# A change to a kernel

A Trainium2 kernel in Tile. Each change is traced through the code before it is run; then its result is given, and at the end why.

## The inputs

From the reference program:

~~~python
kernel_name = 'mk_macaron_d2_jaxref_r4_e44e8f'
~~~

The reference program's inputs, by name, type and shape:

~~~text
L0_attn_x: float32 [2, 2048, 256]
L0_attn_Wq: float32 [256, 256]
L0_attn_Wk: float32 [256, 256]
L0_attn_Wv: float32 [256, 256]
L0_attn_Wff: float32 [256, 256]
L0_attn_bff: float32 [256]
L0_ffn_gate_w: float32 [6, 256]
L0_ffn_gate_b: float32 [6]
L0_ffn_ew1: float32 [6, 256, 256]
L0_ffn_ew2: float32 [6, 256, 256]
L0_ffn_ew3: float32 [6, 256, 256]
L0_ffn_fc1: float32 [256, 256]
L0_ffn_fc2: float32 [256, 256]
L0_ffn_fc3: float32 [256, 256]
L1_attn_w_q: float32 [256, 256]
L1_attn_w_k: float32 [256, 256]
L1_attn_w_v: float32 [256, 256]
L1_attn_w_o: float32 [256, 256]
L1_attn_rel_emb: float32 [65, 16]
L1_ffn_wf: float32 [256, 256]
L1_ffn_uf: float32 [256, 256]
L1_ffn_bf: float32 [256]
L1_ffn_wi: float32 [256, 256]
L1_ffn_ui: float32 [256, 256]
L1_ffn_bi: float32 [256]
L1_ffn_wc: float32 [256, 256]
L1_ffn_uc: float32 [256, 256]
L1_ffn_bc: float32 [256]
L1_ffn_wo: float32 [256, 256]
L1_ffn_uo: float32 [256, 256]
L1_ffn_bo: float32 [256]
L1_ffn_in_c: float32 [256]
~~~

## The kernel

This version passes the check below. Parts that the changes do not touch are left out, as marked.

~~~python
from contextlib import ExitStack
import concourse.bass as bass
import concourse.tile as tile
from concourse import mybir
from concourse.bass import ds, ts
from concourse.bass_types import dram_disjoint_views
from concourse.masks import make_identity
from concourse._compat import with_exitstack
F32 = mybir.dt.float32
AF = mybir.ActivationFunctionType
ALU = mybir.AluOpType
AX = mybir.AxisListType
PSUM = bass.MemoryType.PSUM
DRAM = bass.MemoryType.DRAM
P = 128
B = 2
S = 2048
D = 256
H = 16
DH = 16
NT = B * S
NC = NT // P
TB = 512
NTB = NT // TB
CPB = TB // P
SB = S // TB
NKB = S // P
NE = 6
NF = NE + 1
G = 4
J = 4
# ... lines 32 to 34 left out
MASKED = -1e30
EPS = 1e-5
@with_exitstack
def macaron_kernel(ctx: ExitStack, tc: tile.TileContext, t: dict, out: bass.AP):
    nc = tc.nc
    const = ctx.enter_context(tc.tile_pool(name="const", bufs=1))
    ident = const.tile([P, P], F32, name="ident")
# ... lines 42 to 55 stand in the diff
    def bank():
        return psum.tile([P, TB], F32, name="s")
    def tokens_slot():
        return slots.tile([P, CPB, D], F32, name="b")
    def features_slot():
        return slots.tile([P, 2, TB], F32, name="b")
    def pool(stack, name, bufs=1, side=None):
        return stack.enter_context(
            tc.tile_pool(name=name, bufs=bufs, side=side, reuse_waits="tile")
        )
    class Norm:
        def __init__(self):
            self.mv, self.rstd, self.xn, self.xnT = {}, {}, {}, {}
        def stat(self, b, c):
            if c == 0:
                self.mv[b] = small.tile([P, CPB, 2], F32, name="mv", bufs=NTB)
# ... lines 72 to 74 left out
        def root(self, b):
            ve = small.tile([P, CPB], F32, name="ve")
            nc.gpsimd.tensor_scalar_add(ve, self.mv[b][:, :, 1], EPS)
            self.rstd[b] = small.tile([P, CPB], F32, name="rstd", bufs=NTB)
# ... lines 79 to 83 left out
        def normal(self, b, engine, dst=None):
            self.xn[b] = tokens_slot() if dst is None else dst
            mv, rstd = self.mv.pop(b), self.rstd.pop(b)
            for c in range(CPB):
                engine.tensor_scalar(
                    self.xn[b][:, c, :], x[:, b * CPB + c, :], mv[:, c, 0:1],
                    rstd[:, c : c + 1], ALU.subtract, ALU.mult,
                )
        def turn(self, b):
            self.xnT[b] = features_slot()
            for kc in range(2):
                pt = bank()
                for c in range(CPB):
                    nc.tensor.transpose(pt[:, ts(c, P)], self.xn[b][:, c, ts(kc, P)], ident)
                nc.scalar.copy(self.xnT[b][:, kc, :], pt)
    def load(pool, name, src=None):
        src = t[name] if src is None else src
        w = pool.tile(list(src.shape), F32, name=name)
        nc.sync.dma_start(out=w, in_=src)
# ... lines 103 to 108 stand in the diff
                ps, lhsT=w[:, kc, cols], rhs=rhs[:, kc, :],
                start=start and kc == 0, stop=stop and kc == 1,
            )
    ENGINES = {mybir.EngineType.PE, mybir.EngineType.Activation, mybir.EngineType.DVE}
    HB = NTB // 2
    HC = NC // 2
    NST = 2 * HC + NE - 1
    EW = 3 * D
    dram0 = ctx.enter_context(tc.tile_pool(name="dram0", bufs=1, space=DRAM))
# ... lines 118 to 120 left out
    def moe(w, ws, gate_w, gate_b, rev, tri, iota, z, behind, last, gathered):
        with ExitStack() as s:
            keep = pool(s, "moe_keep")
            sm = pool(s, "moe_sm")
            wk = pool(s, "moe_wk", 3)
            ones = keep.tile([P, P], F32, name="ones")
            nc.vector.memset(ones, 1.0)
            xn, xnT = z.xn, z.xnT
            weight, place, oneh, half, hh = {}, {}, {}, {}, {}
            def norm(b):
                normal(b)
                if b not in xnT:
# ... lines 133 to 136 left out
            def normal(b):
                if b not in xn:
                    z.normal(b, nc.vector, keep.tile([P, CPB, D], F32, name=f"xn{b}"))
            def some(shape, name, dtype=F32):
                return sm.tile(shape, dtype, name=name)
            def route(h):
                full = [P, HC, NE]
                pg = bank()
                for kc in range(2):
                    for j in range(HB):
                        nc.tensor.matmul(
                            pg[rows(j), :], lhsT=gate_w[:, kc, :], rhs=xnT[h * HB + j][:, kc, :],
                            start=kc == 0, stop=kc == 1,
                        )
                lgT = wk.tile([P, TB], F32, name="lgT", bufs=1)
                nc.scalar.copy(lgT, pg)
                pl = bank()
                for c in range(CPB):
                    nc.tensor.transpose(pl[:, ts(c, P)], lgT[:, ts(c, P)], ident)
                prob = some(full, "prob")
                nc.vector.tensor_tensor(
# ... lines 158 to 160 left out
                    ALU.add,
                )
                nc.vector.tensor_scalar_max(prob, prob, -87.0)
                nc.scalar.activation(prob, prob, AF.Exp, scale=-1.0)
                nc.vector.tensor_scalar_add(prob, prob, 1.0)
                nc.vector.reciprocal(prob, prob)
                col = [small.tile([P, HC, 1], F32, name=f"col{i}", bufs=2) for i in range(2)]
# ... lines 168 to 170 left out
                for i in range(2):
                    src = prob if i == 0 else rest
                    m, r = col[i], col[2]
                    nc.vector.tensor_reduce(m[:, :, 0], src, AX.X, ALU.max)
                    nc.vector.tensor_tensor(cand, src, m.to_broadcast(full), ALU.is_equal)
                    nc.vector.tensor_tensor(cand, cand, rev.to_broadcast(full), ALU.mult)
                    nc.vector.tensor_reduce(r[:, :, 0], cand, AX.X, ALU.max)
                    hot = oh[:, ts(i, HC), :]
                    nc.vector.tensor_tensor(hot, cand, r.to_broadcast(full), ALU.is_equal)
                    if i == 0:
                        nc.vector.scalar_tensor_tensor(rest, hot, -2.0, prob, ALU.mult, ALU.add)
                wsum = col[3]
                nc.vector.tensor_tensor(wsum, col[0], col[1], ALU.add)
                nc.vector.tensor_scalar_add(wsum, wsum, 1e-8)
                nc.vector.reciprocal(wsum, wsum)
                for i in range(2):
                    nc.vector.scalar_tensor_tensor(
                        col[i], col[i], 0.5, wsum, ALU.mult, ALU.mult
                    )
                weight[h], oneh[h] = col, oh
            def sort(h):
# ... lines 192 to 196 left out
                nc.tensor.matmul(pc[:, n : 2 * n], lhsT=ones, rhs=flat, start=True, stop=True)
# ... lines 198 to 202 left out
                while d < 2 * HC:
                    old, now = sums
                    nc.vector.tensor_copy(now[:, :d], old[:, :d])
                    nc.vector.tensor_tensor(now[:, d:], old[:, d:], old[:, :-d], ALU.add)
# ... lines 207 to 215 left out
                first = some([P, NE], "first")
# ... lines 217 to 229 left out
                at = place[h] = small.tile([P, 2 * HC], mybir.dt.int32, name="at", bufs=2)
# ... lines 231 to 280 left out
            def experts(h, exi, between):
# ... lines 282 to 317 left out
                def down(i):
# ... lines 319 to 326 left out
                    nc.scalar.copy(y, po[:, 0:D])
                    nc.sync.dma_start(out=results[h][ts(i, P), :], in_=y)
# ... lines 329 to 339 left out
            def combine(h, c):
                for i in range(2):
                    yg = (wk if gathered is None else gathered).tile(
                        [P, D], F32, name="yg", bufs=6 if gathered is None else 12
                    )
                    k = i * HC + c
                    nc.gpsimd.indirect_dma_start(
                        out=yg, out_offset=None, in_=results[h],
                        in_offset=bass.IndirectOffsetOnAxis(ap=place[h][:, k : k + 1], axis=0),
                    )
                    xs = x[:, h * HC + c, :]
                    nc.vector.scalar_tensor_tensor(
                        xs, yg, weight[h][i][:, c, :], xs, ALU.mult, ALU.add
# ... lines 353 to 358 left out
            with tc.manual_schedule(engines={mybir.EngineType.Pool}):
                stats(0)
                stats(1)
                norm(0)
                stats(2)
                norm(1)
# ... lines 365 to 367 left out
                norm(2)
                shared_part(0, 2)
                norm(3)
# ... lines 371 to 385 left out
                norm(4)
                norm(5)
# ... lines 388 to 393 left out
                norm(6)
                norm(7)
# ... lines 396 to 411 left out
                def rest(n):
                    for _ in range(n):
                        c = next(chunks, None)
                        if c is not None:
# ... lines 416 to 423 left out
                down(7)
                rest(4)
                if gathered is None:
                    rest(HC)
            xnT.clear()
            return rest
# ... lines 430 to 436 stand in the diff
            self.mnegs = []
            for n in range(2):
# ... lines 439 to 445 stand in the diff
            if c == CPB - 1:
                self.norm.root(blk)
                self.norm.normal(blk, nc.gpsimd)
                self.add_bias(blk)
        def add_bias(self, blk):
            if self.bias is not None:
                xs = x[:, ts(blk, CPB), :]
                nc.gpsimd.tensor_tensor(xs, xs, self.bias.to_broadcast([P, CPB, D]), ALU.add)
        def ln_transpose(self, b, qc):
            self.norm.turn(b * SB + qc)
            del self.norm.xn[b * SB + qc]
        def xnT(self, b, qc):
            return self.norm.xnT[b * SB + qc]
        def values(self, v, wv, b, qc, half, row):
            w = HV * VW
            nc.gpsimd.memset(v[:, :, w:], 0.0)
            dst = v[:, :, 0:w].rearrange("p k (h d) -> p k h d", d=VW)
            nc.gpsimd.memset(dst[:, :, :, DH:], 1.0)
            pv = bank()
            for c in range(CPB):
                for kc in range(2):
                    nc.tensor.matmul(
                        pv[:, ts(c, P)], lhsT=self.xnT(b, qc)[:, kc, ts(c, P)],
                        rhs=wv[:, kc, ts(half, P)], start=kc == 0, stop=kc == 1,
                    )
            pv = pv.rearrange("p (k h d) -> p k h d", k=CPB, h=HV)
            if row is None:
                nc.scalar.copy(dst[:, :, :, 0:DH], pv)
            else:
                nc.vector.tensor_tensor(
                    dst[:, :, :, 0:DH], pv,
                    row.rearrange("p (o h d) -> p o h d", o=1, h=1)
                    .to_broadcast([P, CPB, HV, DH]), ALU.add,
                )
        def subtract(self, t):
            pm = bank()
            for qb in range(CPB):
                nc.tensor.transpose(
                    pm[:, ts(qb, P)],
                    self.mnegs[t % 2][:, qb].rearrange("p j r -> p (j r)"), ident,
                )
            nc.vector.tensor_tensor(self.q[t], self.q[t], pm, ALU.add)
        def gather(self, t, pv, parts, q0=0):
            if t not in self.o:
                self.o[t] = self.wk.tile([P, TB], F32, name="o")
                nc.scalar.copy(self.o[t], pv)
                return
            part = self.wk.tile([P, TB], F32, name="part", bufs=parts)
            nc.scalar.copy(part[:, q0:], pv[:, q0:])
            o = self.o[t][:, q0:]
            nc.gpsimd.tensor_tensor(o, o, part[:, q0:], ALU.add)
        def divide(self, t, b, qc, g, own):
            if (b, qc) not in self.cn:
                self.cn[b, qc] = (
                    self.wk.tile([P, CPB, D], F32, name="cn") if own else tokens_slot()
                )
            po = bank()
            for qb in range(CPB):
                nc.tensor.transpose(po[:, ts(qb, P)], self.o[t][:, ts(qb, P)], ident)
            po = po.rearrange("p (a j r) -> p a j r", a=CPB, j=J)
            r = self.wk.tile([P, CPB, J, 1], F32, name="r")
            nc.vector.reciprocal(r, po[:, :, :, DH : DH + 1])
            nc.vector.tensor_tensor(
                self.cn[b, qc][:, :, ts(g, J * DH)].rearrange("p a (j d) -> p a j d", j=J),
                po[:, :, :, 0:DH], r.to_broadcast([P, CPB, J, DH]), ALU.mult,
            )
        def outputs_T(self, b, qc):
            self.cT[b, qc] = features_slot()
            for kc in range(2):
                pt = bank()
                for qb in range(CPB):
                    nc.tensor.transpose(
                        pt[:, ts(qb, P)], self.cn[b, qc][:, qb, ts(kc, P)], ident
                    )
                nc.scalar.copy(self.cT[b, qc][:, kc, :], pt)
        def outputs(self, b, qc, half):
            po = bank()
            for c in range(2):
                for kc in range(2):
                    nc.tensor.matmul(
                        po[:, ts(c, D)], lhsT=self.cT[b, qc][:, kc, ts(half * 2 + c, P)],
                        rhs=self.wo[:, kc, :], start=kc == 0, stop=kc == 1,
                    )
            c0 = (b * SB + qc) * CPB
            xs = x[:, ds(c0 + half * 2, 2), :].rearrange("p c d -> p (c d)")
            nc.vector.tensor_tensor(xs, po, xs, ALU.add)
    class Jobs(dict):
        def at(self, step, fn, *args):
            self.setdefault(step, []).append((fn, args))
        def run(self, step):
            for fn, args in self.get(step, ()):
# ... lines 537 to 566 stand in the diff
                ps = bank()
                nc.tensor.matmul(
                    ps, lhsT=q[t][rows(j), ts(qb, P)], rhs=kT[b, g][rows(j), ts(kc, TB)],
                    start=True, stop=True,
                )
                nc.vector.tensor_reduce(mx[t][:, qb * J + j, kc : kc + 1], ps, AX.X, ALU.max)
                if u == NKB - 1 and j == last_j:
                    m = z.mnegs[t % 2].rearrange("p a j r -> p (a j) r")
                    nc.vector.tensor_reduce(m[:, :, DH], mx[t], AX.X, ALU.max, negate=True)
            def exponential(t, kb, j):
                b, qc, g = groups[t]
                st = bank()
                nc.tensor.matmul(
# ... lines 580 to 586 stand in the diff
                pv = bank()
                for j in range(J):
                    h = (g % 2) * J + j
                    nc.tensor.matmul(
                        pv[rows(j), :], lhsT=v[b, g // 2][:, kb, ds(h * VW, 32)],
                        rhs=z.pTs.pop((t, kb, j)), start=True, stop=True,
                    )
# ... lines 594 to 596 left out
            PER = 8
            for t in range(NG):
                at(PER * t + 8, z.subtract, t)
            for b in range(B):
                first = b * SB * G * PER
                for qc in range(SB) if b else ():
                    for c in range(CPB):
                        at(first - 43 + 4 * qc + c, z.ln_stats, b, qc, c)
                    at(first - 37 + 4 * qc, z.ln_transpose, b, qc)
# ... lines 606 to 621 stand in the diff
                    at(PER * t + 20, z.outputs, b, qc, 0)
                    at(PER * t + 20, z.outputs, b, qc, 1)
            for step, fn, *args in tail:
                at(PER * NG + step, fn, *args)
            for step in range(min(jobs), max(jobs) + 1):
                todo = jobs.get(step, [])
                for n in range(2):
                    te, tm = (step - 9) // PER, step // PER
                    ke, um = ((step - 9) % PER) * 2 + n, (step % PER) * 2 + n
                    exps = 0 <= te < NG
                    last_j = 1 if exps else 3
                    for j in range(J):
                        if exps:
                            exponential(te, ke, j)
                        if 0 <= tm < NG:
                            largest(tm, um, (j + 2) % J if exps else j)
                    for fn, args in todo[n * (len(todo) + 1) // 2 :][: (len(todo) + 1 - n) // 2]:
                        fn(*args)
                    unit = 2 * (step - 9) + n - 1
                    if 0 <= unit < NG * NKB:
                        weighted(unit // NKB, unit % NKB)
    def recurrence(w, norm, store, rest, normals, turns):
        with ExitStack() as s:
            keep = pool(s, "rec_keep")
            wk = pool(s, "rec_wk", 2)
            GATES = (("f", AF.Sigmoid), ("i", AF.Sigmoid), ("c", AF.Tanh))
            bias0, c1, c2 = {}, {}, {}
            def first_bias():
                pb = bank()
                for k, (n, _) in enumerate(GATES):
                    for m in range(2):
                        for kc in range(2):
                            nc.tensor.matmul(
                                pb[:, ds(2 * k + m, 1)], lhsT=w[f"u{n}"][:, kc, ts(m, P)],
                                rhs=w["in_c"][:, kc : kc + 1], start=kc == 0, stop=kc == 1,
                            )
                for k, (n, _) in enumerate(GATES):
                    bias0[n] = keep.tile([P, 2], F32, name=f"bias0{n}")
                    nc.vector.tensor_tensor(
                        bias0[n], pb[:, ds(2 * k, 2)], w[f"b{n}"], ALU.add
                    )
            def normal(cb):
                for step in range(2):
                    if step * SB + cb not in norm.xn:
                        norm.stats(step * SB + cb)
                        norm.normal(step * SB + cb, nc.vector)
            def turn(cb):
                for step in range(2):
                    if step * SB + cb not in norm.xnT:
                        norm.turn(step * SB + cb)
                    norm.xn.pop(step * SB + cb)
            def xnT(cb, step):
                return norm.xnT[step * SB + cb]
            def gate(cb, step, m):
                g = {}
                for n, fn in GATES:
                    pg = bank()
                    mm2(pg, w[f"w{n}"], ts(m, P), xnT(cb, step), stop=step == 0)
                    if step == 1:
                        mm2(pg, w[f"u{n}"], ts(m, P), c1[cb], start=False)
                    bias = bias0[n] if step == 0 else w[f"b{n}"]
                    g[n] = wk.tile([P, TB], F32, name=f"g{n}")
                    nc.scalar.activation(g[n], pg, fn, bias=bias[:, m : m + 1])
                state = c1 if step == 0 else c2
                if m == 0:
                    state[cb] = wk.tile([P, 2, TB], F32, name=f"state{step}")
                c = state[cb][:, m, :]
                nc.vector.tensor_tensor(g["i"], g["i"], g["c"], ALU.mult)
                if step == 0:
                    nc.vector.scalar_tensor_tensor(
                        c, g["f"], w["in_c"][:, m : m + 1], g["i"], ALU.mult, ALU.add
                    )
                else:
                    nc.vector.tensor_tensor(c, g["f"], c1[cb][:, m, :], ALU.mult)
                    nc.vector.tensor_tensor(c, c, g["i"], ALU.add)
            def final(cb):
                cu = wk.tile([P, CPB, D], F32, name="cu")
                for half in range(CPB // 2):
                    po = bank()
                    for c in range(2):
                        for kc in range(2):
                            nc.tensor.matmul(
                                po[:, ts(c, D)], lhsT=c2[cb][:, kc, ts(half * 2 + c, P)],
                                rhs=w["uo"][:, kc, :], start=kc == 0, stop=kc == 1,
                            )
                    nc.vector.tensor_tensor(
                        cu[:, ds(half * 2, 2), :], po.rearrange("p (c d) -> p c d", c=2),
                        w["bo"].to_broadcast([P, 2, D]), ALU.add,
                    )
                return cu
            def output(cb, step, half, cu):
                po = bank()
                for c in range(2):
                    for kc in range(2):
                        nc.tensor.matmul(
                            po[:, ts(c, D)], lhsT=xnT(cb, step)[:, kc, ts(half * 2 + c, P)],
                            rhs=w["wo"][:, kc, :], start=kc == 0, stop=kc == 1,
                        )
                hs = wk.tile([P, TB], F32, name="hs", bufs=3)
                nc.vector.tensor_tensor(
                    hs, po, cu[:, ds(half * 2, 2), :].rearrange("p c d -> p (c d)"), ALU.add
                )
                nc.scalar.activation(hs, hs, AF.Tanh)
                ch = (step * SB + cb) * CPB + half * 2
                xs = x[:, ch : ch + 2, :].rearrange("p c d -> p (c d)")
                nc.vector.scalar_tensor_tensor(xs, hs, 0.5, xs, ALU.mult, ALU.add)
                if store:
                    nc.sync.dma_start(out=x_out[:, ds(ch, 2), :], in_=x[:, ds(ch, 2), :])
            def outputs(cb):
                cu = final(cb)
                for step in range(2):
                    for half in range(CPB // 2):
                        output(cb, step, half, cu)
# ... lines 735 to 742 left out
            for cb in range(SB):
                if cb + 1 < SB:
# ... lines 745 to 747 left out
                if cb + 2 < SB:
# ... lines 749 to 751 left out
                if cb + 2 < SB:
                    turn(cb + 2)
                turns(cb)
                gate(cb, 1, 1)
                if cb:
                    outputs(cb - 1)
            outputs(SB - 1)
# ... lines 759 to 770 stand in the diff
            MX = SB + 1
            NBAND = 3
            leads = []
            for n in range(NBAND):
                a_ = z.keep.tile([P, P - BAND + CPB * J * BW], F32, name=f"band{n}")
                nc.gpsimd.memset(a_[:, 0 : P - BAND], 0.0)
                leads.append(a_)
            def tables(b, qc):
# ... lines 779 to 813 stand in the diff
                for qb in range(CPB):
                    nc.tensor.matmul(
                        pr[:, ts(qb, P)], lhsT=q[t][:, ts(qb, P)], rhs=relk,
                        start=True, stop=True,
                    )
                u = wk.tile([P, CPB * J, BAND], F32, name="s2", bufs=4)
                nc.scalar.copy(u.rearrange("p a d -> p (a d)"), pr)
# ... lines 821 to 825 left out
                c = band[t] = lead[t][:, P - BAND :].rearrange(
                    "p (a j k) -> p a j k", a=CPB, j=J
# ... lines 828 to 838 left out
            def largest(t, qb, c, j):
                b, qc, g = groups[t]
                i = qc * CPB + qb
                ps = bank()
                lhsT = q[t][rows(j), ts(qb, P)]
                m = mx[t][:, qb, j]
                def product(cols, c, k0, n):
                    nc.tensor.matmul(
                        ps[:, ds(cols, n)], lhsT=lhsT, rhs=kT[b, c, g][rows(j), ds(k0, n)],
                        start=True, stop=True,
                    )
                if c is not None:
                    n = min(TB, i * P - BAND - c * TB)
# ... lines 852 to 859 left out
                else:
                    if i:
                        product(0, qc - 1, TB - BAND, BAND)
# ... lines 863 to 868 left out
                nc.vector.tensor_tensor_reduce(
                    out=at_, in0=ps[:, lo:BW], in1=at_, scale=1.0, scalar=3.0 * MASKED,
                    op0=ALU.add, op1=ALU.max, accum_out=m[:, qc : qc + 1],
                )
                if qb:
                    nc.vector.tensor_reduce(m[:, qc + 1 : qc + 2], ps[:, ds(BW, n)], AX.X, ALU.max)
                done[t, qb] = done.get((t, qb), 0) + 1
                if done[t, qb] < J:
                    return
                mneg = z.mnegs[t % 2][:, qb]
                nc.vector.tensor_reduce(
                    mneg[:, :, DH], mx[t][:, qb, :, 0 : qc + 1 + (qb > 0)], AX.X, ALU.max,
                    negate=True,
                )
                nc.gpsimd.tensor_tensor(
                    band[t][:, qb], band[t][:, qb],
                    mneg[:, :, DH : DH + 1].to_broadcast([P, J, BW]), ALU.add,
# ... lines 886 to 888 left out
                pd[t] = dramp.tile([CPB * J, P * (BW + 1) + 1], F32, name="pd")
# ... lines 890 to 904 left out
            def exp_bank(t, kb, j):
                if (t, kb, j) not in st:
                    st[t, kb, j] = bank()
                return st[t, kb, j]
            def exp_far(t, kb, j):
                b, qc, g = groups[t]
                qb = kb - qc * CPB
                ps = exp_bank(t, kb, j)
                k = kT[b, kb // CPB, g][rows(j), ts(kb % CPB, P)]
                q0 = 0
                if qb >= -1:
                    q0 = (qb + 1) * P
                    if q0 < TB:
                        nc.tensor.matmul(
                            ps[0 : P - BAND, ds(q0, P)], lhsT=k[:, 0 : P - BAND],
                            rhs=q[t][rows(j), ds(q0, P)], start=True, stop=True,
# ... lines 921 to 923 left out
                if q0 < TB:
# ... lines 925 to 928 left out
            def exp_band(t, kb, j):
                b, qc, g = groups[t]
                qb = kb - qc * CPB
                ps = exp_bank(t, kb, j)
                if qb >= 0:
                    nc.tensor.transpose(ps[:, ts(qb, P)], band[t][:, qb, j, BAND:], ident)
                if qb + 1 < CPB:
                    nc.tensor.transpose(
                        ps[:, ts(qb + 1, P)], lead[t][:, ds(((qb + 1) * J + j) * BW, P)], ident
                    )
            def exp(t, kb, j):
                q0 = max(0, kb - groups[t][1] * CPB) * P
                z.pTs[t, kb, j] = wk.tile([P, TB], F32, name="pT", bufs=8)
                nc.scalar.activation(z.pTs[t, kb, j][:, q0:], st.pop((t, kb, j))[:, q0:], AF.Exp)
            def weighted(t, kb):
                b, qc, g = groups[t]
                q0 = max(0, kb - qc * CPB) * P
                pv = bank()
                for j in range(J):
                    h = (g % 2) * J + j
                    nc.tensor.matmul(
                        pv[rows(j), q0:],
                        lhsT=v[b, kb // CPB, g // 2][:, kb % CPB, ds(h * VW, 32)],
                        rhs=z.pTs.pop((t, kb, j))[:, q0:], start=True, stop=True,
                    )
                z.gather(t, pv, 3, q0)
            def positions_load(t):
                wb[t] = wk.tile([P, CPB, J * BAND], F32, name="s2", bufs=4)
                nc.sync.dma_start(
                    out=wb[t].rearrange("p a (j d) -> p (a j) d", j=J),
# ... lines 959 to 964 left out
            def positions_T(t):
                pw = bank()
                for qb in range(CPB):
                    nc.tensor.transpose(pw[:, ts(qb, P)], wb[t][:, qb, :], ident)
                wT[t] = wk.tile([P, TB], F32, name="s2", bufs=4)
                nc.vector.tensor_copy(wT[t], pw)
            def positions(t):
                pv = bank()
                nc.tensor.matmul(pv, lhsT=relv, rhs=wT[t], start=True, stop=True)
                z.gather(t, pv, 3)
            Ms, Me, Es, Ee, Rs, By = ([] for _ in range(6))
            for n, (b, qc, g) in enumerate(groups):
                size = 2 * (qc + 1)
# ... lines 978 to 985 stand in the diff
                start = Me[-1] + 2
                if n:
                    start = max(start, Ee[-1] + 1)
                Es.append(start)
                Ee.append(start + size - 1)
                Rs.append(start + (3 if size == 2 else 4))
            largest_at, exp_at = Jobs(), Jobs()
            for n, (b, qc, g) in enumerate(groups):
                for i, piece in enumerate(pieces(qc)):
                    largest_at.at(Ms[n] + i // 2, None, n, *piece)
                for i, kb in enumerate(key_blocks(qc)):
                    exp_at.at(Es[n] + i // 2, None, n, kb)
# ... lines 998 to 1027 stand in the diff
                at(Rs[n], positions, n)
                end = max(Rs[n], Ee[n] + 1)
                at(end + 1, z.divide, n, b, qc, g, False)
                if g == G - 1:
                    at(end + 2, z.outputs_T, b, qc)
                    at(end + 3, z.outputs, b, qc, 0)
                    at(end + 4, z.outputs, b, qc, 1)
            for step, fn, *args in tail:
                at(Me[-1] + step, fn, *args)
            ready = []
            for step in range(min(jobs), max(jobs) + 1):
# ... lines 1039 to 1041 left out
                for n in range(2):
                    e = exps[n] if n < len(exps) else None
                    m = maxs[n] if n < len(maxs) else None
                    qb = e[1] - groups[e[0]][1] * CPB if e is not None else -2
                    if -1 <= qb < CPB - 1:
                        for j in range(J):
                            exp_band(*e, j)
                    for j in range(J):
                        if e is not None:
# ... lines 1051 to 1053 left out
                        if m is not None:
                            largest(*m, (j + 2) % J if e is not None else j)
                    if qb == CPB - 1:
                        for j in range(J):
                            exp_band(*e, j)
                            exp(*e, j)
                    for fn, args in todo[n * (len(todo) + 1) // 2 :][: (len(todo) + 1 - n) // 2]:
                        fn(*args)
                    for a_ in ready:
                        weighted(*a_)
                    ready = [e] if e is not None else []
    def load_all(stack, pool_, names):
        return {n: load(pool_, n) for n in names}
    def run_moe(norm, behind, last, clear=False, gathered=None):
        with ExitStack() as s:
# ... lines 1069 to 1073 left out
            for e in range(NE):
                nc.sync.dma_start(out=w[:, :, ts(e, EW)], in_=t["we"][:, :, ts(e, EW)])
# ... lines 1076 to 1083 left out
            return moe(
                w, ws, gate_w, gate_b, rev, tri, iota, norm, behind, last, gathered
            )
    def recurrence_weights(wp):
        return {
            n: load(wp, n)
            for n in (
                "wf", "uf", "wi", "ui", "wc", "uc", "wo", "uo", "bf", "bi", "bc", "bo", "in_c",
            )
        }
    dram1 = ctx.enter_context(tc.tile_pool(name="dram1", bufs=1, space=DRAM))
    dramp = ctx.enter_context(tc.tile_pool(name="dramp", bufs=2, space=DRAM))
    skew = []
    def fill_skew():
        with ExitStack() as s:
# ... lines 1099 to 1102 left out
            for n in range(2):
                u = dram1.tile([CPB * J, P * UW], F32, name=f"skew{n}")
                for m in range(CPB * J):
                    nc.sync.dma_start(out=u[m].rearrange("(r w) -> r w", w=UW), in_=fill)
                skew.append(u)
    def nothing(i):
        pass
    def layernorm_jobs(jobs, norm, b, i):
        for c in range(CPB):
            jobs.at(i + c, norm.stat, b, c)
        jobs.at(i + CPB, norm.root, b)
        jobs.at(i + CPB, norm.normal, b, nc.gpsimd)
        jobs.at(min(i + CPB + 3, NST + 1), norm.turn, b)
    with tc.manual_schedule(engines=ENGINES):
        n0, n1, n2, n3, n4, n5 = (Norm() for _ in range(6))
        with ExitStack() as s:
            wp = pool(s, "wa0")
            ahead = Jobs()
            for b in range(SB):
                layernorm_jobs(ahead, n1, b, HC + 4 + CPB * b)
            run_moe(n0, ahead.run, nothing, clear=True)
            weights = [load(wp, n) for n in ("a0_q", "a0_k", "a0_v", "a0_o", "a0_b")]
# ... lines 1125 to 1128 left out
            tail.append((7, n2.stats, 3))
            attention0(n1, tail, *weights)
        fill_skew()
        with ExitStack() as s:
# ... lines 1133 to 1142 left out
            rest = run_moe(n2, ahead.run, last, gathered=pool(s, "gathered"))
            w1 = ExitStack()
            wp = pool(w1, "w1", side="right")
            a = {n: load(wp, f"a1_{n}") for n in ("q", "k", "v", "o", "rel0_row")}
            relk, relv, kbias = (load(wp, n) for n in ("relk", "relv", "rel0_col"))
            fp = pool(s, "rel")
            relk0, relv0 = load(fp, "relk0"), load(fp, "relv0")
# ... lines 1150 to 1156 stand in the diff
                    n4.stats(cb - 2)
                    n4.normal(cb - 2, nc.vector)
            def turns(cb):
                if cb > 1:
                    n4.turn(cb - 2)
                    n4.xn.pop(cb - 2)
            recurrence(rec, n3, False, rest, normals, turns)
        tail = []
        for i, b in enumerate((0, SB)):
            tail += [(3 + 2 * i, n5.stats, b), (4 + 2 * i, n5.normal, b, nc.vector),
                     (5 + 2 * i, n5.turn, b)]
        attention1(n4, tail, a, relk, relv, kbias, dramp, skew)
        w1.close()
        with ExitStack() as s:
            recurrence(recurrence_weights(pool(s, "wr", side="right")), n5, True, nothing, nothing, nothing)
def _layout(i):
    import numpy as np
# ... lines 1174 to 1183 stand in the diff
    def expert(w1, w3, w2):
        return np.concatenate([kc(w1), kc(w3), kc(w2)], 2)
    ew = zip(i["L0_ffn_ew1"], i["L0_ffn_ew3"], i["L0_ffn_ew2"])
    o["we"] = np.concatenate([expert(*e) for e in ew], 2)
    o["ws"] = expert(i["L0_ffn_fc1"], i["L0_ffn_fc2"], i["L0_ffn_fc3"])
    o["gate_w"] = np.zeros((P, 2, 32), f)
    o["gate_w"][:, :, :NE] = kc(i["L0_ffn_gate_w"])
# ... lines 1191 to 1197 stand in the diff
        o[n] = kc(i[f"L1_ffn_{n}"])
# ... lines 1199 to 1230 stand in the diff
    import concourse.bacc as bacc
    from concourse.bass_utils import run_bass_kernel_spmd
    nc = bacc.Bacc("TRN2", target_bir_lowering=False, num_devices=1)
    laid = _layout({n: np.asarray(a) for n, a in inputs.items()})
    arrays, t = {}, {}
    for n, a in laid.items():
        arrays[f"in_{n}"] = a
        t[n] = nc.dram_tensor(f"in_{n}", a.shape, mybir.dt.from_np(a.dtype), kind="ExternalInput").ap()
# ... lines 1239 to 1242 left out
    return r.results[0]["out_0"].reshape(B, S, D)
~~~

## The check

Each version is built for the chip and then run in the instruction-level simulator with its race detector on. The run must end, and the outputs must be finite and agree with the reference within bounds. A version can fail by a data race, a semaphore race, a deadlock, NaN or inf, wrong values, a read of memory that it has not written, or a refusal by the build. The simulator fills memory that was never written with NaN and refuses most reads of bytes that still belong to an earlier tile. Tile gives a tile its slot at its first write; tiles of one tag take their slots in the order in which the code first writes them, while other ready work may be reordered; a deadlock over slots is found when the kernel is built.

## Change 1, to the kernel above

~~~diff
--- before.py
+++ after.py
@@ -42,14 +42,12 @@
     make_identity(nc, ident)
     mhalf = const.tile([P, CPB], F32, name="mhalf")
     nc.gpsimd.memset(mhalf, -0.5)
-    krow = const.tile([P, 1], F32, name="krow")
     xpool = ctx.enter_context(tc.tile_pool(name="xpool", bufs=1))
     x = xpool.tile([P, NC, D], F32, name="x")
     x_in = t["x"].rearrange("(c p) d -> p c d", p=P)
     x_out = out.rearrange("(c p) d -> p c d", p=P)
     for b in range(NTB):
         nc.sync.dma_start(out=x[:, ts(b, CPB), :], in_=x_in[:, ts(b, CPB), :])
-    nc.sync.dma_start(out=krow, in_=t["krow"])
     psum = ctx.enter_context(tc.tile_pool(name="psum", bufs=8, space=PSUM))
     slots = ctx.enter_context(tc.tile_pool(name="slots", bufs=8))
     small = ctx.enter_context(tc.tile_pool(name="small", bufs=3))
@@ -103,6 +101,15 @@
         return w
     def rows(j):
         return slice(32 * j, 32 * j + 32)
+    def spread(dst, src, i):
+        for j in range(J):
+            nc.sync.dma_start(
+                out=dst[32 * j : 32 * j + DH], in_=src[ds(64 * i + DH * j, DH), :]
+            )
+    def pad_keys(dst):
+        n = dst.shape[-1]
+        for j in range(J):
+            nc.sync.dma_start(out=dst[32 * j + DH : 32 * j + 32], in_=t["pads"][j, :, 0:n])
     def mm2(ps, w, cols, rhs, start=True, stop=True):
         for kc in range(2):
             nc.tensor.matmul(
@@ -430,7 +437,7 @@
     HV = H // 2
     VW = DH + 1
     class Pieces:
-        def __init__(self, s, name, norm, weights_o, bias):
+        def __init__(self, s, name, norm, weights_o, bias, queries):
             self.keep = pool(s, name + "_keep")
             self.wk = pool(s, name + "_wk", 2)
             self.norm, self.wo, self.bias = norm, weights_o, bias
@@ -439,7 +446,14 @@
                 m = self.keep.tile([P, CPB, J, 32], F32, name=f"mneg{n}")
                 nc.gpsimd.memset(m, 0.0)
                 self.mnegs.append(m)
+            self.qs = [
+                self.keep.tile([P, TB], F32, name=f"q{n}") for n in range(queries)
+            ]
             self.cn, self.cT, self.o, self.pTs, self.q = ({} for _ in range(5))
+        def clear_queries(self, t):
+            for i in range(2):
+                self.q[t + i] = self.qs[(t + i) % len(self.qs)]
+                nc.gpsimd.memset(self.q[t + i], 0.0)
         def ln_stats(self, b, qc, c):
             blk = b * SB + qc
             self.norm.stat(blk, c)
@@ -537,30 +551,42 @@
                 fn(*args)
     def attention0(norm, tail, wq, wk_, wv, wo, bff):
         with ExitStack() as s:
-            z = Pieces(s, "a0", norm, wo, bff)
+            z = Pieces(s, "a0", norm, wo, bff, 4)
             kpool = pool(s, "a0_k", side="right")
             vpool = pool(s, "a0_v", side="right")
             wk, q = z.wk, z.q
             groups = [(b, qc, g) for b in range(B) for qc in range(SB) for g in range(G)]
             NG = len(groups)
             kT, v, mx = {}, {}, {}
+            keep_k = [kpool.tile([P, S], F32, name=f"kT{n}") for n in range(5)]
+            padded = set()
             def keys(b, g, qc):
-                if qc == 0:
-                    kT[b, g] = kpool.tile([P, S], F32, name="kT", bufs=5)
+                for i in range(2):
+                    n = (b * G + g + i) % 5
+                    kT[b, g + i] = keep_k[n]
+                    if (n, qc) not in padded:
+                        padded.add((n, qc))
+                        pad_keys(keep_k[n][:, ts(qc, TB)])
                 pk = bank()
-                mm2(pk, wk_[:, :, g], slice(None), z.xnT(b, qc))
-                nc.scalar.activation(kT[b, g][:, ts(qc, TB)], pk, AF.Identity, bias=krow)
+                mm2(pk, wk_, ts(g // 2, P), z.xnT(b, qc))
+                packed = wk.tile([P, TB], F32, name="packed")
+                nc.scalar.copy(packed, pk)
+                for i in range(2):
+                    spread(kT[b, g + i][:, ts(qc, TB)], packed, i)
             def vals(b, half, qc):
                 if qc == 0:
                     v[b, half] = vpool.tile([P, NKB, HV * VW + DH - 1], F32, name="v", bufs=3)
                 z.values(v[b, half][:, ts(qc, CPB), :], wv, b, qc, half, None)
             def queries(t):
                 b, qc, g = groups[t]
+                z.clear_queries(t)
                 pq = bank()
-                mm2(pq, wq[:, :, g], slice(None), z.xnT(b, qc))
-                q[t] = wk.tile([P, TB], F32, name="q", bufs=3)
-                nc.scalar.activation(q[t], pq, AF.Copy, scale=1.0 / 16.0)
-                mx[t] = wk.tile([P, CPB * J, SB], F32, name="mx")
+                mm2(pq, wq, ts(g // 2, P), z.xnT(b, qc))
+                packed = wk.tile([P, TB], F32, name="packed")
+                nc.scalar.activation(packed, pq, AF.Copy, scale=1.0 / 16.0)
+                for i in range(2):
+                    spread(q[t + i], packed, i)
+                    mx[t + i] = wk.tile([P, CPB * J, SB], F32, name="mx", bufs=4)
             def largest(t, u, j):
                 b, qc, g = groups[t]
                 qb, kc = u // SB, u % SB
@@ -580,7 +606,7 @@
                     st, lhsT=kT[b, g][rows(j), ts(kb, P)], rhs=q[t][rows(j), :],
                     start=True, stop=True,
                 )
-                z.pTs[t, kb, j] = wk.tile([P, TB], F32, name="pT", bufs=12)
+                z.pTs[t, kb, j] = wk.tile([P, TB], F32, name="pT", bufs=8)
                 nc.scalar.activation(z.pTs[t, kb, j], st, AF.Exp)
             def weighted(t, kb):
                 b, qc, g = groups[t]
@@ -606,16 +632,16 @@
                 for qc in range(0 if b else SB):
                     norm.xn.pop(qc)
                     at(-1, z.add_bias, qc)
-                for g in range(G):
+                for g in range(0, G, 2):
                     for qc in range(SB):
-                        due = first - 6 + PER * g + qc
-                        at(due if b else (-1 if g < 2 else 2 * g - 1 + qc // 2), keys, b, g, qc)
+                        at(first - 7 + PER * g + qc if b else -1, keys, b, g, qc)
                 for half in range(2):
                     for qc in range(SB):
                         due = first + 1 + 16 * half + qc
                         at(due if b else 6 + half * 2 + qc // 2, vals, b, half, qc)
             for t, (b, qc, g) in enumerate(groups):
-                at(PER * t - 1, queries, t)
+                if t % 2 == 0:
+                    at(PER * t - 2, queries, t)
                 at(PER * t + 18, z.divide, t, b, qc, g, True)
                 if g == G - 1:
                     at(PER * t + 19, z.outputs_T, b, qc)
@@ -759,12 +785,13 @@
             norm.xnT.clear()
     def attention1(norm, tail, w, relk, relv, kbias, dramp, skew):
         with ExitStack() as s:
-            z = Pieces(s, "a1", norm, w["o"], None)
+            z = Pieces(s, "a1", norm, w["o"], None, 6)
             wk, q = z.wk, z.q
             groups = []
             for b in range(B):
                 groups += [(b, 1, g) for g in range(G)]
-                groups += [(b, qc, g) for g in range(G) for qc in (2, 0)]
+                for g in range(0, G, 2):
+                    groups += [(b, qc, g + i) for qc in (2, 0) for i in range(2)]
                 groups += [(b, 3, g) for g in range(G)]
             NG = len(groups)
             kT, v, mx, band, cos, sin, wb, wT, st, pd, lead = ({} for _ in range(11))
@@ -779,35 +806,45 @@
                 for d, n in ((cos, "cos"), (sin, "sin")):
                     d[b, qc] = wk.tile([P, TB], F32, name=n)
                     nc.sync.dma_start(out=d[b, qc], in_=t[n][:, ts(qc, TB)])
-            def rotate(dst, wa, b, qc, bias):
+            def rotate(wa, b, qc, g, bias):
                 pa = bank()
-                mm2(pa, wa, slice(None), z.xnT(b, qc))
+                mm2(pa, wa, ts(g // 2, P), z.xnT(b, qc))
                 xa = wk.tile([P, TB], F32, name="s2", bufs=4)
                 nc.scalar.copy(xa, pa)
                 xb = wk.tile([P, TB], F32, name="s2", bufs=4)
                 nc.vector.stream_shuffle(xb, xa, [i ^ 1 for i in range(32)])
                 e = nc.vector if step < 0 else nc.gpsimd
-                e.tensor_tensor(dst, xa, cos[b, qc], ALU.mult)
+                e.tensor_tensor(xa, xa, cos[b, qc], ALU.mult)
                 e.tensor_tensor(xb, xb, sin[b, qc], ALU.mult)
                 if bias is not None:
                     e.tensor_scalar_add(xb, xb, bias)
-                e.tensor_tensor(dst, dst, xb, ALU.add)
+                e.tensor_tensor(xa, xa, xb, ALU.add)
+                return xa
+            keep_k, packed = {}, {}
+            for qc in range(1, SB):
+                for g in range(G):
+                    keep_k[qc, g] = z.keep.tile([P, TB], F32, name=f"kT{qc}{g}")
+                    pad_keys(keep_k[qc, g])
             def keys(b, qc, g):
-                if qc:
-                    kT[b, qc, g] = wk.tile([P, TB], F32, name="kT", bufs=12)
-                elif g % 2 == 0:
+                if qc == 0:
                     pair = features_slot()
-                    for i in range(2):
-                        kT[b, qc, g + i] = pair[:, i, :]
-                rotate(kT[b, qc, g], w["k"][:, :, g], b, qc, kbias)
+                for i in range(2):
+                    k = kT[b, qc, g + i] = keep_k[qc, g + i] if qc else pair[:, i, :]
+                    if qc == 0:
+                        pad_keys(k)
+                packed[b, qc, g] = rotate(w["k"], b, qc, g, kbias)
+            def keys_out(b, qc, g, i):
+                spread(kT[b, qc, g + i], packed[b, qc, g], i)
             def vals(b, qc, half):
                 v[b, qc, half] = wk.tile([P, CPB, HV * VW + DH - 1], F32, name="v", bufs=8)
                 z.values(v[b, qc, half], w["v"], b, qc, half, w["rel0_row"])
             def queries(t):
                 b, qc, g = groups[t]
-                q[t] = wk.tile([P, TB], F32, name="q", bufs=4)
-                rotate(q[t], w["q"][:, :, g], b, qc, None)
-                mx[t] = wk.tile([P, CPB, J, MX], F32, name="mx")
+                z.clear_queries(t)
+                xa = rotate(w["q"], b, qc, g, None)
+                for i in range(2):
+                    spread(q[t + i], xa, i)
+                    mx[t + i] = wk.tile([P, CPB, J, MX], F32, name="mx", bufs=2)
             def by_position(t):
                 b, qc, g = groups[t]
                 pr = bank()
@@ -978,8 +1015,8 @@
                 start = Me[-1] + 1 if n else 0
                 free = Es[n - NBAND] + (4 if groups[n - NBAND][1] else 2) if n >= NBAND else -9
                 start = max(start, free + 4 - size)
-                if n > 3:
-                    start = max(start, Ee[n - 4] + 2)
+                if n > 5 and n % 2 == 0:
+                    start = max(start, Ee[n - 5] + 4)
                 Ms.append(start)
                 Me.append(start + size - 1)
                 By.append(max(free, start - 3))
@@ -998,30 +1035,34 @@
             jobs = Jobs()
             at = jobs.at
             index = {x_: n for n, x_ in enumerate(groups)}
-            early = [
-                max(Ms[n] - 6, Ee[n - 4] + 1) if n > 3 else Ms[n] - 6 for n in range(NG)
-            ]
+            early = {
+                n: max(Ms[n] - 6, Ee[n - 5] + 1) if n > 5 else Ms[n] - 6 for n in range(0, NG, 2)
+            }
             for n in range(NG):
                 at(Me[n] + 1, z.subtract, n)
-            for n in range(NG):
+            for n in early:
                 at(early[n], queries, n)
             for b in range(B):
                 for qc in range(SB):
                     f = Ms[index[b, max(qc, 1), 0]]
                     done_ = {2: 1, 3: 0}.get(qc)
-                    free = early[index[b, done_, G - 1]] if done_ is not None else f - 12
+                    free = early[index[b, done_, G - 2]] if done_ is not None else f - 12
                     at(max(f - 12, free), tables, b, qc)
                     if b or qc > 1:
                         for c in range(CPB):
-                            at(f - 13 + c, z.ln_stats, b, qc, c)
-                        at(f - 7, z.ln_transpose, b, qc)
-                    for g in range(G):
+                            at(f - 14 + c, z.ln_stats, b, qc, c)
+                        at(f - 8, z.ln_transpose, b, qc)
+                    for g in range(0, G, 2):
                         f = Ms[index[b, max(qc, 1), g]]
-                        at(f - 4 + (qc == 0), keys, b, qc, g)
+                        at(f - 6 + (qc == 0), keys, b, qc, g)
+                        for i in range(2):
+                            last_ = Ee[index[b - 1, SB - 1, g + i]] if b and qc else -99
+                            at(max(f - 6 + (qc == 0), last_ + 1), keys_out, b, qc, g, i)
                     for half in range(2):
-                        at(Es[index[b, max(qc, 1), 2 * half]] - 1 + (qc == 0), vals, b, qc, half)
+                        due = Es[index[b, max(qc, 1), 2 * half]] - 1 + (qc == 0)
+                        at(due if b or qc > 1 or half else -2, vals, b, qc, half)
             for n, (b, qc, g) in enumerate(groups):
-                at(max(By[n], early[n] + 1), by_position, n)
+                at(max(By[n], early[n - n % 2] + 2), by_position, n)
                 at(Rs[n] - 3, positions_load, n)
                 at(Rs[n] - 2, positions_exp, n)
                 at(Rs[n] - 1, positions_T, n)
@@ -1150,7 +1191,6 @@
             def normals(cb):
                 if cb == 1:
                     nc.vector.tensor_scalar_mul(a["q"], a["q"], 0.25)
-                    nc.vector.tensor_tensor(kbias, kbias, krow, ALU.add)
                     nc.vector.tensor_tensor(relk, relk, relk0, ALU.subtract)
                     nc.vector.tensor_tensor(relv, relv, relv0, ALU.subtract)
                 if cb > 1:
@@ -1174,10 +1214,6 @@
     f = np.float32
     def kc(w):
         return np.ascontiguousarray(w.T.reshape(2, P, w.shape[0]).transpose(1, 0, 2))
-    def heads(w):
-        a = np.zeros((P, 2, G, J, 32), f)
-        a[..., :DH] = kc(w).reshape(P, 2, G, J, DH)
-        return a.reshape(P, 2, G, P)
     def col(v):
         return np.ascontiguousarray(v.reshape(2, P).T)
     o = {"x": i["L0_attn_x"].reshape(NT, D)}
@@ -1191,7 +1227,7 @@
     o["gate_b"] = np.broadcast_to(i["L0_ffn_gate_b"], (P, 1, NE))
     o["tri"] = np.triu(np.ones((P, P), f), 1)
     o["iota"] = np.broadcast_to(np.arange(NC + NE - 1, dtype=f), (P, NC + NE - 1))
-    o["a0_q"], o["a0_k"] = heads(i["L0_attn_Wq"]), heads(i["L0_attn_Wk"])
+    o["a0_q"], o["a0_k"] = kc(i["L0_attn_Wq"]), kc(i["L0_attn_Wk"])
     o["a0_v"], o["a0_o"] = kc(i["L0_attn_Wv"]), kc(i["L0_attn_Wff"])
     o["a0_b"] = np.broadcast_to(i["L0_attn_bff"], (P, 1, D))
     for n in ("wf", "uf", "wi", "ui", "wc", "uc", "wo", "uo"):
@@ -1199,32 +1235,30 @@
     for n in ("bf", "bi", "bc", "in_c"):
         o[n] = col(i[f"L1_ffn_{n}"])
     o["bo"] = np.broadcast_to(i["L1_ffn_bo"], (P, 1, D))
-    o["a1_q"], o["a1_k"] = heads(i["L1_attn_w_q"]), heads(i["L1_attn_w_k"])
+    o["a1_q"], o["a1_k"] = kc(i["L1_attn_w_q"]), kc(i["L1_attn_w_k"])
     o["a1_v"], o["a1_o"] = kc(i["L1_attn_w_v"]), kc(i["L1_attn_w_o"])
     rel = i["L1_attn_rel_emb"]
     near = rel[1 : BAND + 1]
     relk, relk0 = np.zeros((P, P), f), np.zeros((P, P), f)
     relv, relv0 = np.zeros((P, P), f), np.zeros((P, P), f)
-    rel0 = np.zeros((P, 1), f)
+    rel0 = np.tile(rel[0], P // DH).reshape(P, 1)
     for j in range(J):
         a = slice(32 * j, 32 * j + DH)
         d = slice(32 * j, 32 * j + BAND)
         relk[a, d], relk0[a, d] = near.T, rel[0][:, None]
         relv[d, a], relv0[d, a] = near, rel[0][None, :]
-        rel0[a, 0] = rel[0]
     o["relk"], o["relk0"], o["relv"], o["relv0"], o["rel0_col"] = relk, relk0, relv, relv0, rel0
     o["a1_rel0_row"] = np.broadcast_to(rel[0], (P, DH))
-    o["krow"] = np.zeros((P, 1), f)
-    o["krow"][DH::32] = 1.0
+    o["pads"] = np.zeros((J, DH, S), f)
+    o["pads"][:, 0] = 1.0
     o["rev"] = np.broadcast_to(np.arange(NE, 0, -1, dtype=f), (P, 1, NE))
     inv = (f(1.0) / f(10000.0) ** (np.arange(0, DH, 2, dtype=f) / f(DH))).astype(f)
     ang = np.outer(np.arange(S, dtype=f), inv).astype(f)
     for n, fn in (("cos", np.cos), ("sin", np.sin)):
-        a = np.zeros((J, 32, S), f)
-        a[:, :DH] = np.repeat(fn(ang).T, 2, axis=0)
+        a = np.repeat(fn(ang).T, 2, axis=0)
         if n == "sin":
-            a[:, 0:DH:2] *= -1.0
-        o[n] = a.reshape(P, S)
+            a[0:DH:2] *= -1.0
+        o[n] = np.tile(a, (P // DH, 1))
     return {n: np.ascontiguousarray(a) for n, a in o.items()}
 def kernel(**inputs):
     import numpy as np
~~~

### Trace

1. Hunks in order.
- Const: `krow` and its DMA go.
- New `spread` (4 DMAs of 16 partitions) and `pad_keys` (4 DMAs from `t["pads"]`).
- `Pieces`: `qs`, fixed [P,TB] tiles in `keep`; `clear_queries` memsets two.
- attention0: five fixed `keep_k`, `padded`, tag `packed` (2 bufs), `mx` 4 bufs, `pT` 12 to 8; `keys`/`queries` per pair of groups, at other steps.
- attention1: 6 `qs`, new group order, `rotate` returns its `s2` tile, fixed `keep_k[qc, g]`, `keys_out`, `Ms`/`early` rules, earlier jobs, `vals` at -2.
- `kbias` add dropped; `_layout`: compact weights, tiled `rel0`, `cos`, `sin`, new `pads`.

2. Head mapping. `ts(g // 2, P)` with g even yields eight heads, 16 rows each, starting at head 4g. `spread` reads `ds(64 * i + DH * j, DH)`: group g+i, head j, written to `dst[32 * j : 32 * j + DH]`. That equals the old `heads()` layout. `kc(w)` is [P,2,256], so `w[:, kc, cols]` is [P,128]. Legal.

3. Row 16 of each strip. Previously k held 1 there through `krow`. Now `o["pads"][:, 0] = 1.0` lands on row 32j+16 and zeros follow. q is memset whole, then `subtract` adds the negated maximum on row 16. Rows 17 to 31 are zero on both sides. Are all 32 rows written before `rows(j)` is read? `pad_keys` covers 16 and `spread` the other 16, in attention0 under `(n, qc) not in padded`, in attention1 at the start or, for `pair`, inside `keys`. Every byte has a writer. `pad_keys` reads the outer dict `t`; the integer `t` of the loops is local to other functions.

4. Rotary tables. Rows are now 8 copies of 16; the shuffle `i ^ 1` stays inside pairs, and the sign is on even rows. `rel0` tiled eight times gives each packed row its own value. Consistent.

5. attention0 reuse of q: `queries(t)` at 8t-2 overwrites q[t-4] and q[t-3]. The last `exponential(t-3)` is at step 8(t-3)+16 = 8t-8. First trip: t=0 at -2; its maxima start at 0. Middle: t=16 at 126; q[13] ended at 120. Last: t=30 at 238; q[27] ended at 232.

6. attention0 reuse of keys. For b=1 the indices are 4,0,1,2. Keys g=0 run at 121..124 and overwrite tile 0, whose reader t=12 ended at 112. Keys g=2 run at 137..140 and overwrite tiles 1 and 2; t=13 ended at 120 and t=14 at 128. Group 16 needs its keys at 128 and group 18 at 144. Tile 3 stays with t=15. `xnT(1,3)` is turned at 103, before 124. Since these are the same tile objects, the framework's access history orders the DMAs behind earlier readers.

7. `pT` with 8 slots: each unit creates 4, then `weighted` of the preceding unit frees 4. Unit k needs its 4 while unit k-1 holds 4: exactly 8. `weighted(k-2)` stands before `exponential(k)` in code, so no cycle.

8. Space. attention0: q +2 KiB, `packed` +4, `pT` -8, `mx` +0.5, weights -4. attention1: q +4 KiB, keys 24 either way, weights -4. No growth in either.

9. attention1 schedule by hand (M first-last, E first-last): n0 0-3, 5-8; n1 4-7, 9-12; n4 16-21, 23-28; n6 28-29, 35-36; n8 32-37, 39-44; n12 48-55, 57-64; n13 56-63, 65-72; n14 64-71, 73-80; n15 72-79, 81-88; n16 80-83, 89-92; n18 88-91, 97-100; n19 93-96; n20 97-102.

10. q with six tiles: `early[n]` is at least `Ee[n - 5] + 1`, so q[n-6] and q[n-5] are finished. n=6: max(22, 13) = 22. `Ms` is at least `Ee[n - 5] + 4`, so `by_position` at early+2 still precedes it. n=18: early 82, `by_position` 85, maxima at 88.

11. Fixed keys for b=1. Last readers per g in b=0 end at 64, 72, 80, 88. For qc=1, g=0: `keys` at 74, both `keys_out` at 74. For g=2: `keys` at 82, i=0 at 82, i=1 at 89, before group 19 at 93. qc=2 starts at 91. No key tile is overwritten early.

12. Does the `s2` tile held from 82 to 89 exhaust the four slots? wb15 lives from 82 (Rs 85 minus 3). At 82 `queries(18)` takes xa and xb, then `keys` two more after those are consumed. At 83 `keys(1,0,2)` takes xa and xb: held + wb15 + 2 = 4. At 84: held, wb15, wT15. At 85: held, wT15 and `u` of `by_position(18)`. The maximum is four, and each pair is released by work that precedes the next request. The `u` consumers at lines 821-838 are left out and cannot be checked; on the printed lines there is no cycle.

13. cos/sin, 2 slots. cos(0,2) at 4 follows the last readers of cos(0,1) at 2. cos(0,3) at 38 follows `queries(10)`, also at 38 but appended earlier. cos(1,2) at 85 follows 82; cos(1,3) at 119 follows `queries(26)` in the list. All closed by job order.

14. Tag `b`, 8 slots. Peak at 86: two b=0 pairs (to 88), cn(0,3), xnT(1,0), xnT(1,1), two b=1 pairs, xn(1,2) = 8. The transpose at 89 needs another, after the two pairs end at 88. At 91 `outputs_T` makes 7. Fits.

15. `vals` at -2 for b=0, half 0: xnT(0,0) and xnT(0,1) exist before the jobs, and eight v tiles fit the eight slots. `mx` with 2 in attention1: first written in `largest`, whose groups are sequential, so two suffice. `spread` is an SBUF to SBUF copy with equal dtypes on the sync queue; DMA reaches SBUF and no bank is touched by it. `by_position` multiplies all 128 rows of q, and the memset makes the pad rows finite against zero `relk` rows.

16. Weighing. No certain fault appears. The riskiest access is the packed key tile held from 82 to 89 in `s2`, with the overwrite of `keep_k[1, 3]`. The line `at(max(f - 6 + (qc == 0), last_ + 1), keys_out, b, qc, g, i)` keeps the overwrite behind step 88, and the slot count reaches exactly four. The residual risk is a slot deadlock there or in tag `b`. The forecast is a pass.

Verdict before the run: it passes the check (chance of passing: 82 in 100).

### Result

The version passed the check. It also gave the right result on a Trainium2 chip.

## Why change 1 passed

A near version read memory that it had not written, or went out of bounds:

~~~text
RuntimeError: Attempt to read data for sbuf tensor b_27876 (id: 4297) accessed memory that's potentially conflicting with
  - b_26981 (line 61, id: 4132)
~~~

From that version to this one (the hunks that bear on the fault; 10 others are left out):

~~~diff
--- before.py
+++ after.py
@@ -1056,5 +1057,5 @@
                         at(f - 6 + (qc == 0), keys, b, qc, g)
                         for i in range(2):
-                            last_ = Ee[index[b - 1, SB - 1, g + i]] if b and qc else 0
+                            last_ = Ee[index[b - 1, SB - 1, g + i]] if b and qc else -99
                             at(max(f - 6 + (qc == 0), last_ + 1), keys_out, b, qc, g, i)
                     for half in range(2):
~~~

In attention1 `spread` now fills the 16 head rows of each key strip in a job of its own, `keys_out`, so that job must come before the first `largest` that reads the strip. In attention1 the earliest case is group 0 of b=0, with `Ms` 0. With `last_` at -99, `at(max(f - 6 + (qc == 0), last_ + 1), keys_out, ...)` gives step -6 for qc=1 and -5 for qc=0.

The near version had `else 0`, which moved both to step 1. The step loop runs each step in two halves and calls `largest` before the jobs of each half, so the maxima of step 0 and of the first half of step 1 came first. At qc=1 they read key chunk 0, the `pair` from `features_slot()`, tag `b`. Only `pad_keys` had written it, so its head rows still held an earlier `b` tile. That matches the two `b` tensors in the message. The pairing with this `pair` is likely, as the message names no reading instruction. Only g=0 is hit: g=2 has `Ms` 8, so its jobs stand at 2 and 3 either way.

The deciding rule is the simulator's refusal to read bytes that still belong to an earlier tile. It comes from the check's terms and the message. The order comes from the code.

The trace in hindsight. The forecast was right. The deciding expression was reached in steps 11 and 16, but only for b=1. Step 3 says "Every byte has a writer" without dating the attention1 `spread` against step 0, so the -99 case was never run.

Step 14 is false: "two b=0 pairs (to 88)". The pair of groups g=0 and g=1 is last read by n13, which ends at 72. The other pair is last read by n15 at step 84, so the count at 86 is 6, not 8, and neither of "the two pairs" ends at 88.

Step 12 leaves the `u` consumers on left-out lines. The pass settles its doubt over `s2` slots, and the one over tag `b`.

To carry over. When a tile's fill is split off into a separately scheduled job, compute that job's step for the very first group, default value in the `max` included, and compare it with the first read, remembering whether jobs run before or after the reads of the same step.
